# A change to a kernel

A Trainium2 kernel in raw Bass. Each change is traced through the code before it is run; then its result is given, and at the end why.

## The inputs

The reference program's inputs, by name, type and shape:

~~~text
L0_attn_x: float32 [4, 1024, 256]
L0_attn_Wq_down: float32 [256, 1024]
L0_attn_Wk_down: float32 [256, 1024]
L0_attn_Wv_down: float32 [256, 1024]
L0_attn_Wq_up_c: float32 [64, 8]
L0_attn_Wq_up_e: float32 [64, 8]
L0_attn_Wk_up_c: float32 [64, 8]
L0_attn_Wk_up_e: float32 [64, 8]
L0_attn_Wv_up: float32 [64, 16]
L0_attn_Wc: float32 [256, 256]
L0_ffn_router_w: float32 [8, 256]
L0_ffn_router_b: float32 [8]
L0_ffn_temperature: float32 [1]
L0_ffn_wg: float32 [8, 256, 512]
L0_ffn_wp: float32 [8, 256, 512]
L0_ffn_wo: float32 [8, 512, 256]
~~~

## The kernel

This version passes the check below. Parts that the changes do not touch are left out, as marked.

~~~python
import numpy as np
import concourse.bass as bass
from concourse import mybir
from contextlib import ExitStack
from collections import defaultdict
B, T, C, H, L, DH = 4, 1024, 256, 16, 64, 16
N = B * T
E, FF = 8, 512
NU = 16
NB = T // 128
REG = N + 128
ZERO = E * REG
T1, T2 = (2 * b * NB - E + 1 for b in (2, 3))
TB, NT = 2 * (B - 1) * NB + E - 1, 2 * B * NB + E - 1
TC = NT - T2
GROUPS = ((0, 1), (2,), (3,))
GROUP = (0, 0, 1, 2)
WSZ = 2 * FF * 2 + 4 * C
STEPS = [(q, kb) for q in range(2) for kb in range(4 * q + 4)]
ROWS = (0, 2, 4, 6, 1, 5, 3, 7)
BANKS = (([(7, 0, 512, 0)], 28, 1), ([(7, 512, 1024, 0)], 29, 1), ([(6, 0, 512, 0)], 15, 1),
         ([(4, 512, 640, 0), (6, 512, 896, 128)], 11, 4), ([(5, 0, 512, 0)], 23, 1),
         ([(1, 0, 256, 0), (5, 512, 768, 256)], 18, 4), ([(4, 0, 512, 0)], 8, 1), ([(3, 0, 512, 0)], 24, 1),
         ([(0, 0, 128, 0), (2, 0, 384, 128)], 3, 4))
MAXES = [(p, *bank) for p in range(2) for bank in BANKS]
FIRST = [7, 8, 16, 17, *range(7), *range(9, 16)]
EDGE = [n for n, (q, kb) in enumerate(STEPS) if kb >= 4 * q]
# ... lines 28 to 34 stand in the diff
    def __init__(self):
        self.order, self.at, self.count = [], {}, defaultdict(int)
        self.bank, self.before, self.left, self.held, self.turn = {}, {}, [None] * 3, [False] * 3, 0
        self.score = {}
    def mark(self, sem, *key):
        self.count[sem] += 1
        self.at[key] = self.count[sem]
    def add(self, *item):
        self.order.append(item)
# ... lines 44 to 57 left out
class Model:
    def __init__(self):
        self.now = dict(P=0, A=0, D=0, G=0)
# ... lines 61 to 67 left out
    def of(self, *key):
        return self.end.get(key, NEVER)
    def half(self):
        return NEVER if self.open else self.s[-2] if len(self.s) > 1 else 0
# ... lines 72 to 80 left out
def plan():
    p = Plan()
    add, mark, job, emptied, sjob = p.add, p.mark, p.job, p.emptied, p.sjob
    def fold():
# ... lines 85 to 89 left out
        for i in range(3):
            add("we", i)
            job("we", i)
            emptied("D", "we", i)
# ... lines 94 to 97 left out
    def router_weights():
        yield lambda: 0, -30000
        add("rw", 0)
        job("rw0")
        emptied("D", "rw0")
        job("rw1")
        emptied("A", "rw1")
        e = t.run("P", 0, 700)
        t.x.append(t.run("D", e, 200, "rw0"))
        t.x.append(t.run("A", e, 590, "rw1"))
        yield lambda: t.of("rw1"), -20000
        add("rw", 1)
        job("rw2")
        emptied("D", "rw2")
        t.x.append(t.run("D", t.run("P", 0, 500), 600))
    def projections():
        for u in range(NU):
            when = spaced(U * (u - 3) + PROJECT, U * (u - 3) + PROJECT + 800, 4) if u > 2 else spaced(-40000 + 15000 * u, -39000 + 15000 * u, 4)
            for ch in range(2):
                for kt in range(2):
                    yield (lambda: max(t.half(), t.of("xt", u // 4)) if (not u or parts[u - 1] == 2) and at_step(u, 2 + 2 * ch) else NEVER, lambda: 0)[kt], when[2 * ch + kt]
                    add("pj", u, ch, kt)
                    e = t.run("P", (t.half, lambda: 0)[kt](), 860)
                    t.open = not kt
                    if kt == 0:
                        sjob("pj", u, ch)
# ... lines 124 to 126 left out
                    ropes.append((u, ch, 2, max(a, t.of("kq", u - 1) if u else 0) if u < 3 else 0))
    def at_step(u, n):
        return u < 3 or stage[0] >= 24 * (u - 3) + n
    def rotary():
        def due():
# ... lines 132 to 135 left out
            return NEVER
        while True:
            yield due, -50000
            u, ch, phase, ready = ropes.pop(0)
            add("pj", u, ch, phase)
            if phase == 2:
                for part in "ABC":
                    mark("pool_rope", part, u, ch)
                if ch and u % 4 == 1:
                    t.end["xt", u // 4 + 1] = t.now["P"] + 9000
                t.run("D", ready, 720)
# ... lines 147 to 150 left out
            else:
                mark("act_part", "h", u, ch)
                mark("pool_rope", "D", u, ch)
# ... lines 154 to 159 left out
    def stores():
        for u in range(3, NU):
# ... lines 162 to 165 left out
    def values():
        for b in range(B):
            when = spaced(U * (4 * b - 2), U * 4 * b - 1500, 8) if b else spaced(-25000, -24000, 8)
# ... lines 169 to 178 left out
    def maxima():
        for u in range(NU):
            when = spaced(U * (u - 1) - 1500, U * u - 1700, 20) if u else spaced(-10000, -9000, 20)
            for i in range(len(MAXES)):
                n = i if u else FIRST[i]
                yield lambda: max(t.of("kq", u) if u or i > 3 else t.of("half"), t.banks(2) - 250), when[i]
                add("m", u, n)
                segments = MAXES[n][1]
                edges = sum(k1 == (qb + 1) * 128 for qb, _, k1, _ in segments)
                e = t.run("P", max(t.of("kq", u) if u or i > 3 else t.of("half"), t.banks(2) - 250), 50 + 512 * PAIR + 110 * edges)
                for a in range(2):
                    job("m", u, n, a)
                for a in range(2):
                    emptied("D", "m", u, n, a)
                    t.x.append(t.run("D", e, 600))
            add("mm", u)
            t.run("D", 0, 270, "mm", u)
            yield lambda: max(t.of("mm", u), t.banks()), when[19]
            add("mt", u)
            job("mt", u)
            emptied("D", "mt", u)
            d = t.run("D", t.run("P", max(t.of("mm", u), t.banks()), 110), 400)
# ... lines 201 to 207 left out
    def batch_end(b):
        for i in range(5):
            if i < 4:
                add("et", b, i)
                if b < B - 1:
                    sjob("et", b, i)
                else:
                    job("et", b, i)
                    emptied("A", "et", b, i)
# ... lines 217 to 219 left out
            for n in (2 * i - 2, 2 * i - 1):
                add("ep", b, n)
                job("ep", b, n)
                emptied("D", "ep", b, n)
                yield 1.0
        yield from rstd(("e", b, 8))
# ... lines 226 to 229 left out
    def batch_ends():
        for b in range(B - 1):
            when = spaced(U * (4 * b + 4) + 1500, U * (4 * b + 6), 22)
            for i in range(5):
                if i < 4:
                    yield lambda: max(t.of("ot", 4 * b + 3, 1), t.half()), when[3 * i]
                    add("et", b, i)
                    sjob("et", b, i)
                    a = t.run("A", t.run("P", t.half(), 440), 480, "et", b, i)
# ... lines 239 to 241 left out
                for n in (2 * i - 2, 2 * i - 1):
                    yield lambda: max(t.of("et", b, i - 1), t.banks()), when[3 * i - 2 + n % 2]
                    add("ep", b, n)
                    job("ep", b, n)
                    emptied("D", "ep", b, n)
                    t.x.append(t.run("D", t.run("P", t.banks(), 880), 550))
                    t.run("D", 0, 500)
            mark("rs", "rs", "e", b, 8)
            yield lambda: 0 if still() else NEVER, when[13]
            add("rs0", "e", b, 8)
            d = t.run("A", t.run("D", 0, 200), 400) + 800
            yield lambda: d if still() else NEVER, when[13]
            add("rs1", "e", b, 8)
            d = t.run("D", d, 1600)
            gone = later(1)
            yield lambda: d if still() and gone() else NEVER, when[13]
            add("el", b)
            t.run("D", d, 600, "batch", b)
            gone = later(1)
            for i in range(8):
                yield lambda: d if free() and gone() else NEVER, when[14 + i]
                add("en", b, i)
                gone = later(1)
            gone = later(4)
            yield lambda: 0 if gone() else NEVER, 0
            add("xo", b)
    def route(hf):
        for r in range(3):
            for part in "abcdefghi":
                add("r", hf, r, part)
                if part in "abgi":
                    mark("act_fn", "fn", hf, r, part)
                if part in "ab":
                    mark("dve_fn", "fv", hf, r, part)
                if part in "dfh":
                    job("r", hf, r, part)
                if part in "egi":
                    emptied("D", "r", hf, r, chr(ord(part) - 1))
                yield part
        for part in LAST + TABLES[hf]:
            add("r", hf, 3, part)
            if part == "j":
                mark("act_fn", "fn", hf, 3, part)
                mark("dve_fn", "fv", hf, 3, part)
            if part == "n":
                job("r", hf, 3, part)
            if part == "o":
                emptied("D", "r", hf, 3, "n")
            if part == TABLES[-1][-1]:
                add("rows")
            yield part
    def scatter(b, tile=None):
        for i in range(2 * NB):
            if tile:
                add("go", tile[0])
            add("sc", b, NB * b + i // 2, i % 2)
            yield 1
    def weights():
        for u in range(1, 2 * E // 4 + 1):
            yield lambda: 0 if stage[0] >= 24 * u + 10 else NEVER, 0
            for i in range(4 * u - 4, 4 * u):
                add("wi", i)
            for i in range(4):
                yield lambda: 0 if stage[0] >= 24 * u + 16 + (0, 4, 8, 12)[i] else NEVER, 0
                add("wc", 4 * u - 4 + i)
                t.run("G", t.run("A", 0, 600), 1250)
# ... lines 308 to 313 stand in the diff
            add("xl", b)
    def rows():
        for i, when in enumerate(spaced(U, U * 12, FILLS)):
            yield lambda: 0 if stage[0] else NEVER, when
            add("z", i)
    def free():
        return stage[0] >= 24 * 13 + 8 or not 7 <= stage[0] % 24 < 15
    def still():
        return not 7 <= stage[0] % 24 < 16
    def later(n):
        now = stage[0]
        return lambda: stage[0] >= now + n or stage[0] == 24 * NU - 1
    def routes():
        start, gone = U * 9.7, later(0)
        for when in spaced(start, start + U * 3.7, 27 + len(LAST) + len(TABLES[0])):
            yield lambda: t.of("batch", 1) if gone() and still() else NEVER, when
            part = next(parted[0])
            gone = later(2 if part in ("c", "e", "g", "m1") else 1)
        next(parted[0], None)
        t.end["route", 0] = stage[0] + 3
    def last_routes():
        gone = later(0)
        while True:
            yield lambda: t.of("batch", 2) if gone() and stage[0] < 24 * NU - 1 else NEVER, U * 14.2
            if not next(parted[1], None):
                return
            gone = later(1)
    def scatters():
        for b in GROUPS[0]:
            gone, parts = later(0), scatter(b)
            for _ in range(2 * NB):
                yield lambda: 0 if stage[0] >= t.of("route", 0) and gone() and free() or stage[0] == 24 * NU - 1 else NEVER, 0
                next(parts)
                gone = later(1)
            t.end["gone", b] = stage[0] + 6
    def scores():
# ... lines 350 to 357 stand in the diff
                    add("fe", n - 9)
                for pr in range(2):
                    k = 12 * u + n
                    yield lambda: max(t.half(), t.of("v", b), t.of("pv", k - 3) if k > 2 else 0), U * u + BEFORE[n] + pr * PACE[n] / 2
                    add("s", u, n, pr)
                    stage[0] = 24 * u + 2 * n + pr
                    a = t.run("A", t.run("P", t.half(), 20 + w * PAIR, "s", u), 50 + w * 1.667, "e", k)
# ... lines 365 to 371 stand in the diff
                k, g = 12 * u + n, 2 * u + q
                yield lambda: max(t.of("p", k) if t.of("e", k) < NEVER and full(u, n) else NEVER,
                                  t.of("oc", g - 1) if kb == 0 and g else 0,
                                  t.of("ot", *divmod(g - 1, 2)) if kb == 4 * q + 3 and g else 0), U * u + BEFORE[n] + 600
                add("pv", u, n)
                e = t.run("P", t.of("p", k), 60 + width(n) * 1.72, "pv", k)
# ... lines 378 to 382 left out
    def outputs():
        for u in range(NU):
            for q in range(2):
                yield lambda: max(t.of("oc", 2 * u + q), t.banks()), U * u + 2304 * q + 2500
                add("ot", u, q)
                job("ot", u, q)
                emptied("D", "ot", u, q)
                t.x.append(t.run("D", t.run("P", max(t.of("oc", 2 * u + q), t.banks()), 440), 750, "ot", u, q))
    def run(gen):
        for _ in gen:
            pass
    ropes, parts, stage = [], defaultdict(int), [0]
# ... lines 395 to 401 stand in the diff
        heads = [(head[0](), head[1], i) for i, (_, head) in enumerate(streams) if head]
        heads = [h for h in heads if h[0] < NEVER]
        if not heads:
            break
        first = min(h[1] for h in heads if h[1] > -50000) if any(h[1] > -50000 for h in heads) else 0
        soon = [(when, i) for ready, when, i in heads if ready <= t.now["P"] + 40 and when <= first + AHEAD]
        i = min(soon)[1] if soon else min(h for h in heads if h[1] <= first + AHEAD)[2]
        streams[i][1] = next(streams[i][0], None)
    assert all(head is None for i, (_, head) in enumerate(streams) if i != 3 and i != len(streams) - 1)
# ... lines 411 to 418 stand in the diff
            add("co", n)
            mark("act_co" if n % 2 else "dve_co", "co", n)
            if n % 2:
# ... lines 422 to 432 stand in the diff
            next(due, None)
            yield 1
            if n >= 3 and (n - 3) % 8 == 7:
                due = normalised(n - 10, 8)
        yield from due
    def combine_last():
# ... lines 439 to 441 left out
        for n in range(24, 32):
# ... lines 443 to 445 left out
            if n % 4 == 3:
                yield from normalised(n - 3, 4)
    def rest():
        yield from parted[1]
        first = batch_end(B - 1)
        for _ in scatter(2, tile):
# ... lines 452 to 458 stand in the diff
    done = [0, 0]
    def other(j):
        tile[0] = int(j)
        if j < T2:
            while done[0] < EARLY * j:
                done[0] += 1
                next(early, None)
        if j == T1 - 5:
# ... lines 467 to 472 stand in the diff
        return item in p.order
    def turn_x(j):
        add("tx", j)
        job("tx", j)
        emptied("D", "tx", j)
# ... lines 478 to 502 left out
class Queue:
    def __init__(self, e):
        self.e, self.past = e, {}
    def wait_ge(self, sem, value):
        if self.past.get(sem.name, 0) < value:
            self.past[sem.name] = value
            self.e.wait_ge(sem, value)
def program(nc, x, xT, wdT, wup_q, wup_k, wup_v, wc, cst, rope, rwT, rb, temp, wg, wp, wo, xs, ys, xm, wgh, wgl, out):
# ... lines 511 to 516 left out
    order, at = pl_.order, pl_.at
    ctx = ExitStack()
    with ctx:
        def sb(name, shape, dt=f32, c=ctx):
            return c.enter_context(nc.sbuf_tensor(name, shape, dt))
        def sem(name):
            return ctx.enter_context(nc.semaphore(name))
        pe_x, pe_s, pe_pv, pe_up = (sem(n) for n in ("pe_x", "pe_s", "pe_pv", "pe_up"))
        act_x, act_s, act_o, act_part, act_fn, act_ln, act_w, act_relu, act_ca, act_co, act_xh, act_wc = (
            sem("act_" + n) for n in ("x", "s", "o", "part", "fn", "ln", "w", "relu", "ca", "co", "xh", "wc"))
        dve_x, dve_mm, dve_init, dve_we, dve_c, dve_ve, dve_nm, dve_lg, dve_fn, dve_z2, dve_mask, dve_pos, dve_wgt, dve_eid, dve_co, dve_yg, dve_wl, dve_h, dve_swap = (
            sem("dve_" + n) for n in ("x", "mm", "init", "we", "c", "ve", "nm", "lg", "fn", "z2", "mask", "pos",
                                      "wgt", "eid", "co", "yg", "wl", "h", "swap"))
        pool_rope, pool_init, pool_nrm, pool_part, pool_tri = (sem("pool_" + n) for n in ("rope", "init", "nrm", "part", "tri"))
        d_cst, d_c, d_x, d_z, d_fw, d_fl = (sem("d_" + n) for n in ("cst", "c", "x", "z", "fw", "fl"))
        d_w, d_m, d_g, d_one = ([sem(f"d_{n}{i}") for i in range(3)] for n in ("w", "m", "g", "one"))
        d_kq = [[sem(f"d_kq{i}{ch}") for ch in range(2)] for i in range(3)]
        d_xt, d_y = ([sem(f"d_{n}{i}") for i in range(2)] for n in ("xt", "y"))
# ... lines 535 to 541 stand in the diff
        CST = sb("CST", [128, 3, 128])
        ident, upper, ones = (CST[:, i, :] for i in range(3))
        x1 = sb("x1", [128, 16, 256])
        wgt = sb("wgt", [128, 2, 32])
# ... lines 546 to 549 left out
        eidx, erow, zrow = sb("eidx", [1, NT], i32), sb("erow", [1, NT], i32), sb("zrow", [1, E], i32)
        start, used, filled, begun = (sb(n, [128, E]) for n in ("start", "used", "filled", "begun"))
        RT = sb("RT", [128, 8 * NB * E])
        rs = [sb(f"rs{i}", [128, NB]) for i in range(8)]
# ... lines 554 to 566 left out
        WC = sb("WC", [128, 2, C + E])
        xg = sb("xg", [128, 3, C])
# ... lines 569 to 573 left out
        def xt_(n):
            return sb(n, [128, 2, T], c=att)
        def kq_(n):
            return sb(n, [128, 2, 2, T], c=att)
        XT0, V0, yn0 = xt_("XT0"), sb("V0", [128, 8, H, 17], c=att), sb("yn0", [128, 8, C], c=att)
        with ExitStack() as before:
            WD0, WD1 = (sb(f"WD{i}", [128, 8, C], c=before) for i in range(2))
        KQ1 = kq_("KQ1")
        XT1 = xt_("XT1")
        RP = sb("RP", [128, 2, T], c=att)
        WE = sb("WE", [128, 2, 3 * C + E], c=att)
        tr, tq, t1 = (sb(n, [128, 2, 512], c=att) for n in ("tr", "tq", "t1"))
        ph, pl = (n[:, :, :].rearrange("p a t -> p (a t)") for n in (tr, t1))
        with ExitStack() as before:
            WD2, BMF = sb("WD2", [128, 8, C], c=before), sb("BMF", [128, 4, 128], c=before)
# ... lines 589 to 592 left out
        WP = sb("WP", [128, 4, 2, FF], c=att)
        KQ0 = kq_("KQ0")
        with ExitStack() as before:
            FT, WCT = sb("FT", [128, 3, 2, C], c=before), sb("WCT", [128, 2, C], c=before)
        P = sb("P", [128, 2, 3, 2, 512], c=att)
        V1 = sb("V1", [128, 8, H, 17], c=att)
        XT, V, KQ, WD = [XT0, XT1], [V0, V1], [KQ0, KQ1, KQ2], [WD0, WD1, WD2]
        yn = [yn0, yn1[:, :].rearrange("p (i c) -> p i c", i=8)]
        att.close()
        W, WG = sb("W", [128, E * WSZ]), sb("WG", [128, E * 2 * FF])
# ... lines 603 to 609 stand in the diff
            return X[:, pl_.bank[key], :]
        def claim(q, *key):
            was = pl_.before[key]
            if was:
# ... lines 614 to 622 left out
        def scored(*key):
            return pl_.score[key] + 1
# ... lines 625 to 628 left out
        def route_views(hf):
            nb, i0 = len(GROUPS[hf]), NB * GROUPS[hf][0]
            ni = nb * NB
# ... lines 632 to 642 left out
        def parted(q):
            for i in range(4):
                q.wait_ge(d_ws[i], 32 * E // 2)
        def table(j):
            return 1 if j < T1 else 2 if j < T2 else 3
# ... lines 648 to 651 left out
        def rows_of(b):
            if b == 1:
                return WP[:, 0:2, :, :].rearrange("p a k f -> p (a k f)").rearrange("p (i c) -> p i c", c=C)
            return x1[:, (0, 0, 8, 0)[b]:(0, 0, 8, 0)[b] + 8, :]
        def block_of(n):
            return rows_of(n // 8)[:, n % 8, :]
# ... lines 658 to 664 stand in the diff
            return n % 24
        block = ctx.enter_context(nc.Block())
        @block.sync
        def _(e):
# ... lines 669 to 677 left out
            e.dma_start(XT[0][:, :, :], xTv[:, :, 0:T]).then_inc(d_xt[0], 16)
            e.dma_start(RP[:, :, :], rope).then_inc(d_c, 16)
            e.dma_start(WC[:, :, 0:C], wc.rearrange("(k p) n -> p k n", p=128)).then_inc(d_c, 16)
# ... lines 681 to 683 left out
            def keys(u, ch):
                s = u % 3
                if u >= 3:
                    q.wait_ge(pe_s, scored("s", u - 3, 11, 1))
                q.wait_ge(pe_x, at["x", "fold", 2, 1])
                q.wait_ge(pool_rope, at["D", u, ch])
                qo, ko, cs = (ph, ph, pl), (ph, pl, ph), slice(ch * 512, ch * 512 + 512)
                for sl in range(3):
                    for which, src in ((0, qo[sl]), (1, ko[sl])):
                        for h in range(2):
                            e.dma_start(KQ[s][64 * h + 16 * sl:64 * h + 16 * sl + 16, which, :, cs],
                                        src[64 * which + 32 * h:64 * which + 32 * h + 32, cs]).then_inc(d_kq[s][ch], 16)
# ... lines 696 to 704 left out
            for kind, *a in order:
                if kind == "kq":
                    keys(*a)
                elif kind == "mt":
                    u, = a
                    s = u % 3
                    if u >= 3:
                        q.wait_ge(pe_s, scored("s", u - 3, 11, 1))
                    q.wait_ge(dve_x, at["f", "mt", u])
                    for n in range(2):
                        for h in range(2):
                            e.dma_start(KQ[s][64 * h + 48 + n:64 * h + 49 + n, 0, :, :].rearrange("o p (q t) -> o (p q) t", q=8),
                                        mb[16 * h:16 * h + 16, u % 2, n, :]).then_inc(d_m[s], 16)
                elif kind == "xl":
                    b, = a
                    if b == 1:
                        parted(q)
                    elif b == 3:
                        q.wait_ge(d_xo[0], 16)
                        q.wait_ge(d_sc[0], 32 * NB)
                    e.dma_start(rows_of(b), x[b * T:(b + 1) * T, :].rearrange("(i p) c -> p i c", p=128)).then_inc(d_x, 16)
# ... lines 726 to 732 stand in the diff
                        q.wait_ge(d_ws[i % 4], 32 * (i // 4))
                    e.dma_start(WP[:, i % 4, 0, :], wg[i // 2, i % 2 * 128:i % 2 * 128 + 128, :]).then_inc(d_wi[i % 4], 16)
                elif kind == "ws":
                    i, = a
                    q.wait_ge(pool_part, i + 1)
                    for n, to in ((1, wgh), (0, wgl)):
                        e.dma_start(to[i // 2, i % 2 * 128:i % 2 * 128 + 128, :], WP[:, i % 4, n, :]).then_inc(d_ws[i % 4], 16)
                elif kind == "pj" and a[1:] == [1, 2] and a[0] % 4 == 1 and a[0] // 4 < B - 1:
                    b = a[0] // 4 + 1
                    if b >= 2:
                        q.wait_ge(pe_s, scored("pj", 4 * (b - 2) + 3, 1))
                        q.wait_ge(pe_s, scored("v", b - 2, 3))
                    e.dma_start(XT[b % 2][:, :, :], xTv[:, :, b * T:(b + 1) * T]).then_inc(d_xt[b % 2], 16)
                elif kind == "z":
                    i, = a
                    r = (ZERO + 128) // FILLS
# ... lines 749 to 790 stand in the diff
                        q.wait_ge(d_sc[b], 32 * NB)
                    if j >= T2:
                        q.wait_ge(d_z, 16 * (FILLS + E + 1))
                    if j >= 3:
                        q.wait_ge(pe_x, at["x", "tx", j - 3])
                    q.wait_ge(dve_eid, table(j))
                    row = e.value_load(erow[0:1, j:j + 1], min_val=0, max_val=ZERO)
                    e.dma_start(xg[:, j % 3, :], xs[bass.ds(row, 128), :]).then_inc(d_g[j % 3], 16)
                elif kind == "dn":
# ... lines 800 to 802 left out
                    if j > T2:
# ... lines 804 to 806 left out
                elif kind == "co":
                    n, = a
                    if n % 2:
                        q.wait_ge(act_co, at["co", n])
                    else:
# ... lines 812 to 825 stand in the diff
        def _(e):
            q = Queue(e)
            q.wait_ge(d_cst, 32)
            for kind, *a in order:
# ... lines 830 to 865 left out
                elif kind == "pj":
# ... lines 867 to 870 left out
                    b = claim_half(q, "pj", u, ch)
# ... lines 872 to 875 left out
                    if kt:
                        t.then_inc(pe_s, 1)
                elif kind == "v":
# ... lines 879 to 885 left out
                    if h:
                        t.then_inc(pe_s, 1)
                elif kind == "m":
                    u, n = a
                    p, segments, slot, many = MAXES[n]
                    for ch in range(2 if any(qb >= 4 or k1 > 512 for qb, _, k1, _ in segments) else 1):
                        q.wait_ge(d_kq[u % 3][ch], 192 * (u // 3 + 1))
                    q.wait_ge(dve_init, 2)
                    for h in range(2):
                        b = claim(q, "m", u, n, h)
                        rows, both = slice(64 * h, 64 * h + 48), slice(64 * h, 64 * h + 64)
                        for qb, k0, k1, c in segments:
                            c1, edge = c + k1 - k0, k1 == (qb + 1) * 128
                            t = e.matmul(b[:, c:c1], KQ[u % 3][rows, 0, p, qb * 128:qb * 128 + 128].bitcast(f32r),
                                         KQ[u % 3][rows, 1, p, k0:k1].bitcast(f32r), start=True, stop=not edge, skip_group_check=True)
# ... lines 901 to 909 left out
                elif kind == "s":
# ... lines 911 to 914 left out
                    for ch in range(2):
                        q.wait_ge(d_kq[s][ch], 192 * (u // 3 + 1))
                    q.wait_ge(d_m[s], 64 * (u // 3 + 1))
                    q.wait_ge(d_one[s], 64)
                    for h in range(2):
                        rows = slice(64 * h, 64 * h + 50)
                        t = e.matmul(b[:, h, 0:w], KQ[s][rows, 1, pr, kb * 128:kb * 128 + 128].bitcast(f32r),
                                     KQ[s][rows, 0, pr, qh * 512 + off:qh * 512 + 512].bitcast(f32r), start=True, stop=True)
                    t.then_inc(pe_s, 1)
                elif kind == "pv":
# ... lines 925 to 927 left out
                    q.wait_ge(act_s, scored("s", u, n, 1))
                    if n in EDGE:
                        q.wait_ge(pool_tri, 2 * (8 * u + EDGE.index(n) + 1))
                    q.wait_ge(act_s, scored("v", b, 3))
# ... lines 932 to 936 left out
                    t.then_inc(pe_pv, 1)
# ... lines 938 to 944 left out
                elif kind == "et":
                    n, i = a
                    q.wait_ge(dve_x, at["f", "ot", 4 * n + 3, 1])
                    b = claim_half(q, "et", n, i)[:, 0, :] if n < B - 1 else claim(q, "et", n, i)
# ... lines 949 to 952 left out
                    t.then_inc(pe_s if n < B - 1 else pe_x, 1)
                elif kind == "ep":
                    n, i = a
                    b = claim(q, "ep", n, i)
                    if n < B - 1:
                        q.wait_ge(act_s, scored("et", n, i // 2))
                    else:
                        q.wait_ge(act_x, at["f", "et", n, i // 2])
# ... lines 961 to 993 left out
                elif kind == "up":
# ... lines 995 to 999 left out
                    q.wait_ge(dve_eid, table(j))
                    q.wait_ge(d_fw, 24 * 16)
                    q.wait_ge(d_fl, E * 16)
# ... lines 1003 to 1022 left out
                elif kind == "dn":
# ... lines 1024 to 1026 left out
                    q.wait_ge(dve_eid, table(j))
# ... lines 1028 to 1034 left out
        def _(e):
            q = Queue(e)
            e.preload_act_table_set("natural_log_exp_and_others")
            for kind, *a in order:
# ... lines 1039 to 1045 left out
                elif kind == "pj":
                    u, ch, phase = a
                    cs = slice(ch * 512, ch * 512 + 512)
                    if phase == 1:
                        q.wait_ge(pe_s, scored("pj", u, ch))
                        if u:
                            q.wait_ge(pool_rope, at["B", u - 1, ch])
                        e.copy(tq[:, ch, :], half("pj", u, ch)[:, 0, :]).then_inc(act_s, 1)
                    elif phase == 3:
                        q.wait_ge(pool_rope, at["C", u, ch])
                        e.copy(ph[:, cs].bitcast(f32r), t1[:, ch, :]).then_inc(act_part, 1)
                elif kind == "v":
# ... lines 1058 to 1061 left out
                    q.wait_ge(pe_s, scored("v", b, i))
                    q.wait_ge(dve_init, 2)
                    if b >= 2:
                        q.wait_ge(pe_pv, 48 * (b - 1))
# ... lines 1066 to 1068 left out
                elif kind == "s":
# ... lines 1070 to 1072 left out
                    q.wait_ge(pe_s, scored("s", u, n, pr))
                    if g >= 3:
                        q.wait_ge(pe_pv, g - 2)
# ... lines 1076 to 1078 left out
                elif kind == "oc":
                    u, h = a
                    q.wait_ge(pe_pv, 12 * u + (4 if h == 0 else 12))
# ... lines 1082 to 1084 left out
                elif kind == "et":
# ... lines 1086 to 1090 left out
                    if b < B - 1:
                        q.wait_ge(pe_s, scored("et", b, i))
                        e.copy(yT[:, i % 2, :, :, :], half("et", b, i)[:, 0, :].rearrange("p (i k t) -> p i k t", i=2, k=2)).then_inc(act_s, 1)
                    else:
                        q.wait_ge(pe_x, at["x", "et", b, i])
                        e.copy(yT[:, i % 2, :, :, :], bank("et", b, i).rearrange("p (i k t) -> p i k t", i=2, k=2)).then_inc(act_x, 1)
# ... lines 1097 to 1119 left out
                elif kind == "moe":
                    q.wait_ge(pe_pv, 192)
# ... lines 1122 to 1132 left out
                elif kind == "sp":
                    j, = a
                    q.wait_ge(dve_eid, table(j))
# ... lines 1136 to 1139 left out
                    e.copy(WH[:, j % 2, :].bitcast(f32r), W[:, bass.ds(ex * WSZ + 2 * FF, 2 * FF)]).then_inc(act_w, 1)
# ... lines 1141 to 1172 left out
        def _(e):
# ... lines 1174 to 1197 left out
            for kind, *a in order:
# ... lines 1199 to 1217 left out
                elif kind == "rw":
                    q.wait_ge(pe_x, at["x", "rw2"])
                    e.tensor_copy(WC[:, :, C:C + E], bank("rw2")[:, 0:2 * E].rearrange("p (c e) -> p c e", c=2)).then_inc(dve_x, 1)
# ... lines 1221 to 1224 left out
                elif kind == "pj" and a[2] == 2:
                    u, ch, _ = a
                    q.wait_ge(act_s, scored("pj", u, ch))
                    if u:
                        q.wait_ge(d_kq[(u - 1) % 3][ch], 192 * ((u - 1) // 3 + 1))
# ... lines 1230 to 1239 left out
                elif kind == "mm":
                    u, = a
                    q.wait_ge(dve_x, at["f", "m", u, len(MAXES) - 1 if u else FIRST[-1], 1])
# ... lines 1243 to 1249 left out
                elif kind == "mt":
# ... lines 1251 to 1253 left out
                    if u >= 2:
                        q.wait_ge(dve_x, at["f", "mt", u - 2])
                        q.wait_ge(d_m[(u - 2) % 3], 64 * ((u - 2) // 3 + 1))
# ... lines 1257 to 1261 left out
                elif kind == "ot":
# ... lines 1263 to 1270 left out
                    if b >= 2:
                        q.wait_ge(pe_s, scored("et", b - 2, 3))
                    e.tensor_tensor(yn[b % 2][:, h * 4:h * 4 + 4, g * 64:g * 64 + 64].rearrange("p a (h d) -> p a h d", h=4),
                                    v[:, :, :, 0:16], rec[:, :, :].unsqueeze(3).to_broadcast([128, 4, 4, 16]), ALU.mult).then_inc(dve_x, 1)
                elif kind == "ep":
# ... lines 1276 to 1280 left out
                    q.wait_ge(act_s, scored("v", b, 3))
# ... lines 1282 to 1288 left out
                elif kind == "rs0":
# ... lines 1290 to 1293 left out
                    if k > 1:
                        q.wait_ge(dve_nm, k - 1)
                        q.wait_ge(pool_nrm, 8 * min(k - 1, B))
# ... lines 1297 to 1320 left out
                elif kind == "r":
# ... lines 1322 to 1467 left out
                    elif step == "s4":
                        tile_lists(T1, E)
                        linked()
                        e.tensor_copy(eidx[:, 0:T1], cmps[:, 0:T1]).then_inc(dve_eid, 1)
# ... lines 1472 to 1488 left out
                    elif step == "v3":
                        passed(T2 - T1, E, Z[4])
                        tile_rows(T1, T2 - T1, E, jump2[:, 0:E], base)
                    elif step == "v4":
                        tile_lists(T2 - T1, E)
                        linked()
                        e.tensor_copy(eidx[:, T1:T2], cmps[:, 0:T2 - T1]).then_inc(dve_eid, 1)
                        taken(Z[5], Z[3], Z[4], T2 - T1)
# ... lines 1497 to 1518 left out
                    elif step == "u1":
                        passed(TC, 2 * E, upto2[:, :])
                        tile_rows(T2, TC, 2 * E, jump2[:, :], base)
                    elif step == "u2":
# ... lines 1523 to 1527 left out
                        e.tensor_scalar(eidx[:, T2:NT], cmps[:, 0:TC], float(E - 1), None, ALU.min).then_inc(dve_eid, 1)
                elif kind == "moe":
                    q.wait_ge(pe_pv, 192)
# ... lines 1531 to 1535 left out
                elif kind == "sp":
                    j, = a
                    q.wait_ge(dve_eid, table(j))
# ... lines 1539 to 1541 left out
                    e.tensor_tensor(WL[:, j % 2, :].bitcast(f32r), W[:, bass.ds(ex * WSZ + 2 * FF, 2 * FF)], WH[:, j % 2, :],
# ... lines 1543 to 1548 left out
                elif kind == "cw":
                    for b in (range(B - 1), (B - 1,))[a[0]]:
                        q.wait_ge(d_sc[b], 32 * NB)
                elif kind == "ca":
                    n, = a
# ... lines 1554 to 1560 stand in the diff
                    e.scalar_tensor_tensor(out=z, in0=yg[:, s, 1, :], scalar=wgt[:, 1, n:n + 1], in1=z, op0=ALU.mult,
                                           op1=ALU.add).then_inc(dve_yg, 1)
                    q.wait_ge(dve_yg, n + 1)
                    link(e.bn_stats(st6[:, n % 2, :], z))
                    linked()
                    link(e.bn_aggr(mv[:, c, :], st6[:, n % 2, :]))
                elif kind == "co":
                    n, = a
                    if n % 2 == 0:
                        c = column(n)
                        q.wait_ge(dve_nm, normal(n))
                        e.tensor_scalar(again(n), again(n), lnr[1][:, c:c + 1], lnr[3][:, c:c + 1], ALU.mult, ALU.add).then_inc(dve_co, 1)
        @block.gpsimd
        def _(e):
# ... lines 1575 to 1579 left out
            for kind, *a in order:
                if kind == "pj":
                    u, ch, phase = a
                    cs = slice(ch * 512, ch * 512 + 512)
                    if phase == 2:
                        q.wait_ge(act_s, scored("pj", u, ch))
                        q.wait_ge(d_c, 80)
                        if u:
                            q.wait_ge(d_kq[(u - 1) % 3][ch], 192 * ((u - 1) // 3 + 1))
                        e.tensor_tensor(t1[:, ch, :], tq[:, ch, :], RP[:, 0, cs], ALU.mult).then_inc(pool_rope, 1)
                        q.wait_ge(dve_swap, 2 * u + ch + 1)
                        e.tensor_tensor(tr[:, ch, :], tr[:, ch, :], RP[:, 1, cs], ALU.mult).then_inc(pool_rope, 1)
                        q.wait_ge(pool_rope, at["B", u, ch])
                        e.tensor_tensor(t1[:, ch, :], t1[:, ch, :], tr[:, ch, :], ALU.add).then_inc(pool_rope, 1)
                    elif phase == 3:
                        q.wait_ge(act_part, at["h", u, ch])
                        e.tensor_tensor(pl[:, cs].bitcast(f32r), t1[:, ch, :], ph[:, cs], ALU.subtract).then_inc(pool_rope, 1)
                elif kind == "s":
                    u, n, pr = a
                    if n in EDGE:
                        g = 12 * u + n
                        q.wait_ge(act_s, scored("s", u, n, pr))
# ... lines 1602 to 1608 left out
                elif kind == "sc":
                    b, i, s_ = a
                    q.wait_ge(pool_nrm, NB * (b + 1))
                    q.wait_ge(dve_pos, 2 * GROUP[b] + 2)
                    e.indirect_dma_start(out=xs, out_offset=bass.IndirectOffsetOnAxis(ap=posi[:, s_, i:i + 1], axis=0),
                                         in_=block_of(i), in_offset=None).then_inc(d_sc[b], 16)
                elif kind == "go":
                    if a[0] > 0:
                        q.wait_ge(pe_up, 2 * a[0])
                elif kind == "rows":
                    q.wait_ge(pe_x, at["x", "et", B - 1, 3])
                    e.memset(yn1[:, 0:C], 0.0).then_inc(pool_init, 1)
                elif kind == "moe":
                    q.wait_ge(pe_pv, 192)
# ... lines 1623 to 1640 left out
_OUT = ((B, T, C), "float32")
def kernel(**inputs):
    import concourse.bacc as bacc
    from concourse.bass_utils import run_bass_kernel_spmd
# ... lines 1645 to 1649 left out
    later = [np.where(p[None, :] > r64 + 64 * i, -3.0e38, 0.0) for i in range(2)]
    cst = np.stack([np.eye(128), np.where(p[:, None] < p[None, :], 1.0, 0.0), np.ones((128, 128)), *sel, *later], 1).astype(np.float32)
    inv = (1.0 / np.float32(10000.0) ** (np.arange(0, 8, 2, dtype=np.float32) / np.float32(8))).astype(np.float32)
    fr = np.arange(T, dtype=np.float32)[:, None] * inv[None, :]
    cos, sin = (f(np.concatenate([fr, fr], 1)).astype(np.float32).T for f in (np.cos, np.sin))
    rope = np.zeros((16, 2, T), np.float32)
# ... lines 1656 to 1661 left out
    x = a["L0_attn_x"].reshape(N, C)
    wdT = np.stack([a[f"L0_attn_W{n}_down"].T for n in "qkv"])
    arrays = {
        "x": c(x), "xT": c(x.T), "wdT": c(wdT),
# ... lines 1666 to 1668 left out
        "rwT": c(a["L0_ffn_router_w"].T), "rb": c(a["L0_ffn_router_b"]), "temp": c(a["L0_ffn_temperature"]),
        "wg": c(a["L0_ffn_wg"]), "wp": c(a["L0_ffn_wp"]), "wo": c(a["L0_ffn_wo"]),
    }
    nc = bacc.Bacc("TRN2", target_bir_lowering=False, num_devices=1)
    f32 = mybir.dt.float32
    aps = {k: nc.dram_tensor(k, v.shape, f32, kind="ExternalInput").ap() for k, v in arrays.items()}
    for n in ("xs", "ys"):
# ... lines 1676 to 1682 stand in the diff
    return r.results[0]["out"].reshape(_OUT[0])
~~~

## The check

Each version is built for the chip and then run in the instruction-level simulator with its race detector on. The run must end, and the outputs must be finite and agree with the reference within bounds. A version can fail by a data race, a semaphore race, a deadlock, NaN or inf, wrong values, a read of memory that it has not written, or a refusal by the build. The simulator fills memory that was never written with NaN and refuses most reads of bytes that still belong to an earlier tile.

## Change 1, to the kernel above

~~~diff
--- before.py
+++ after.py
@@ -28,7 +28,7 @@
 NEVER, LATE, U, AHEAD, PAIR = 1 << 60, 200, 4608, 3000, 0.55
 LANDS, PROJECT, MARGIN = 7000, 100, 1000
 FILLS = 128
-EARLY = 2.35
+EARLY = 2.95
 LAST = ["j", "k", "k1", "k2", "l", "l1", "m", "m1", "n", "o", "p", "p1", "q0", "q1"]
 TABLES = (["s", "s1", "s2", "s3", "s4"], ["v", "v1", "v2", "v3", "v4"], ["t", "t1", "u", "u1", "u2"])
 class Plan:
@@ -308,6 +308,14 @@
             yield lambda: 0 if stage[0] >= 24 * (u + 1) + 7 else NEVER, 0
             for i in range(4 * u - 4, 4 * u):
                 add("ws", i)
+    def weight_loads():
+        gone = later(0)
+        for when, pieces in ((24 * 12 + 3, (0, 1)), (24 * 12 + 14, (2, 3)), (24 * 13 + 2, (4, 5)), (24 * 13 + 10, range(11, 18)),
+                             (24 * 14 + 2, range(6, 11)), (24 * 15 + 1, range(18, 24)), (24 * 15 + 3, range(24, 28))):
+            for i in pieces:
+                yield lambda: 0 if stage[0] >= when and gone() and (i < 4 or t.of("et", 2, 3) < NEVER) and (i < 24 or t.of("gone", 1) < NEVER) else NEVER, 0
+                add("fw", i)
+                gone = later(2)
     def residuals():
         for b in range(B):
             yield lambda: 0 if stage[0] >= 24 * min(4 * b + 3, 14) + 10 and (b < 3 or t.of("gone", 0) <= stage[0]) else NEVER, 0
@@ -350,8 +358,6 @@
         for u in range(NU):
             yield lambda: max(t.of("kq", u), t.of("m", u)), U * u
             b = u // 4
-            if u >= 14:
-                add("fw", u)
             for n in range(12):
                 w = width(n)
                 if u == 15 and n > 8:
@@ -365,7 +371,8 @@
                     sjob("s", u, n, pr)
                     t.s.append(a)
                     t.end["p", k] = t.run("G", a, 410) if n in EDGE else a
-        add("fw", NU)
+        for i in range(28, 32):
+            add("fw", i)
     def products():
         for u in range(NU):
             for n, (q, kb) in enumerate(STEPS):
@@ -395,7 +402,7 @@
     parted = [route(hf) for hf in range(len(GROUPS))]
     fold()
     streams = [[g, None] for g in (scores(), products(), outputs(), rotary(), stores(), projections(), maxima(), values(), batch_ends(),
-                                   router_weights(), rows(), routes(), scatters(), weights(), residuals(), last_routes())]
+                                   router_weights(), rows(), routes(), scatters(), weights(), residuals(), weight_loads(), last_routes())]
     for stream in streams:
         stream[1] = next(stream[0])
     while True:
@@ -411,8 +418,8 @@
     add("moe")
     def weighted(n):
         add("ca", n)
-        if n + 4 < 24:
-            add("cx", n + 4)
+        if n >= 11 and n % 2 and (n + 3) // 2 < 12:
+            add("cx", (n + 3) // 2)
     def normalised(n0, size):
         yield from rstd(("c", n0, size))
         for n in range(n0, n0 + size):
@@ -422,11 +429,10 @@
                 yield 1
     def combine():
         add("cw", 0)
-        for n in range(4):
-            add("cx", n)
         due = iter(())
         for n in range(24 + 3):
             if n < 24:
+                add("go", tile[0])
                 add("cg", n)
             if n >= 3:
                 weighted(n - 3)
@@ -452,7 +458,11 @@
             next(first)
             yield 1
         yield from first
-        yield from parted[2]
+        for part in parted[2]:
+            yield part
+            if part in ("c", "e", "g", "m1"):
+                yield
+                yield
         yield from scatter(3, tile)
     tile = [0]
     early, late = rest(), combine()
@@ -467,6 +477,8 @@
             assert add_ed("r", 1, 3, "v4") and add_ed("sc", 2, 23, 1)
         if j == T2 - 5:
             assert add_ed("rows") and add_ed("sc", 3, 31, 1)
+        if j in range(T2 + 1, T2 + 15, 2):
+            add("cx", (j - T2 - 1) // 2)
         if j >= TB + 2:
             next(late, None)
     def add_ed(*item):
@@ -535,7 +547,7 @@
         d_sc = [sem(f"d_sc{i}") for i in range(B)]
         d_cb, d_wi, d_ws = ([sem(f"d_{n}{i}") for i in range(4)] for n in ("cb", "wi", "ws"))
         d_xo = [sem(f"d_xo{i}") for i in range(B - 1)]
-        d_cx, d_o = ([sem(f"d_{n}{i}") for i in range(8)] for n in ("cx", "o"))
+        d_cx, d_o = [sem(f"d_cx{i}") for i in range(4)], [sem(f"d_o{i}") for i in range(8)]
         S = [ctx.enter_context(nc.psum_tensor(f"S{i}", [128, 2, 512], f32)) for i in range(2)]
         O = ctx.enter_context(nc.psum_tensor("O", [128, 512], f32))
         X = ctx.enter_context(nc.psum_tensor("X", [128, 3, 512], f32))
@@ -603,7 +615,7 @@
         WH, WL = sb("WH", [128, 2, 2 * FF]), sb("WL", [128, 2, 2 * FF])
         xh, xl = sb("xh", [128, 2, 2, 128]), sb("xl", [128, 2, 2, 128])
         hh, hT = sb("hh", [128, 2, FF]), sb("hT", [128, 2, 4, 128])
-        xe = sb("xe", [128, 7, 256])
+        xe = sb("xe", [128, 6, 256])
         yt = ot[:, :].rearrange("p (a c) -> p a c", a=2)
         yg = yn1[:, :].rearrange("p (a s c) -> p a s c", a=4, s=2)
         def bank(*key):
@@ -658,7 +670,10 @@
         def again(n):
             if n >= 24:
                 return block_of(n)
-            return x1[:, 8 + n % 15, :] if n % 15 < 8 else xe[:, n % 15 - 8, :]
+            return pair_of(n // 2)[:, n % 2, :]
+        def pair_of(k):
+            i = 2 * (k % 7)
+            return x1[:, 8 + i:10 + i, :] if i < 8 else xe[:, i - 8:i - 6, :]
         def normal(n):
             return at["rs", "c", n // 8 * 8 if n < 24 else n // 4 * 4, 8 if n < 24 else 4]
         def column(n):
@@ -726,7 +741,7 @@
                 elif kind == "xo":
                     b, = a
                     q.wait_ge(pool_nrm, NB * (b + 1))
-                    e.dma_start(xm[b * T:(b + 1) * T, :].rearrange("(i p) c -> p i c", p=128), rows_of(b)).then_inc(d_xo[b], 16)
+                    e.dma_start(xm[b], rows_of(b)).then_inc(d_xo[b], 16)
                 elif kind == "wi":
                     i, = a
                     if i >= 4:
@@ -749,42 +764,49 @@
                     e.dma_start(ys[i * r:i * r + r, :], x[0:r, :]).then_inc(d_z, 16)
                 elif kind == "rows":
                     q.wait_ge(pool_init, 4)
-                    q.wait_ge(dve_eid, 2)
+                    q.wait_ge(dve_eid, 3)
                     zt = yn1[:, 0:C]
                     e.dma_start(xs[ZERO:ZERO + 128, :], zt).then_inc(d_z, 16)
                     for i in range(E):
                         row = e.value_load(zrow[0:1, i:i + 1], min_val=0, max_val=ZERO - 128)
                         e.dma_start(xs[bass.ds(row, 128), :], zt).then_inc(d_z, 16)
-                elif kind == "fw" and a[0] == NU:
-                    q.wait_ge(pe_s, scored("s", 15, 11, 1))
-                    for i in range(4, E):
-                        e.dma_start(WG[:, i * 1024:i * 1024 + 1024].rearrange("p (k f) -> p k f", f=FF),
-                                    wgl[i].rearrange("(k p) f -> p k f", p=128)).then_inc(d_fl, 16)
                 elif kind == "fw":
-                    u, = a
+                    i, = a
                     parted(q)
-                    q.wait_ge(pe_s, scored("s", u - 1, 11, 1))
-                    q.wait_ge(pe_s, scored("pj", 15, 1))
-                    q.wait_ge(pe_s, scored("v", 3, 3))
-                    q.wait_ge(pe_s, scored("et", 2, 3))
-                    q.wait_ge(pe_pv, 12 * 12)
-                    q.wait_ge(pool_rope, at["D", 15, 1])
-                    for ch in range(2):
-                        q.wait_ge(d_kq[0][ch], 192 * 6)
-                    if u == 15:
-                        q.wait_ge(pe_x, at["x", "m", 15, len(MAXES) - 1, 1])
-                        q.wait_ge(d_m[0], 64 * 6)
-                    for i in range(*((0, 18), (18, 24))[u - 14]):
+                    if i < 2:
+                        q.wait_ge(pe_s, scored("pj", 11, 1))
+                        q.wait_ge(pe_s, scored("v", 2, 3))
+                    elif i < 11:
+                        q.wait_ge(pe_pv, 12 * 12)
+                        if i >= 4:
+                            q.wait_ge(pe_s, scored("et", 2, 3))
+                        if i >= 6:
+                            q.wait_ge(pe_s, scored("s", 13, 11, 1))
+                    elif i < 24:
+                        if i >= 18:
+                            q.wait_ge(pe_s, scored("s", 14, 11, 1))
+                        if i >= 22:
+                            q.wait_ge(pe_x, at["x", "m", 15, len(MAXES) - 1, 1])
+                            q.wait_ge(d_m[0], 64 * 6)
+                    elif i < 28:
+                        q.wait_ge(dve_eid, 1)
+                        q.wait_ge(d_xo[1], 16)
+                        q.wait_ge(d_sc[1], 32 * NB)
+                    else:
+                        q.wait_ge(pe_s, scored("s", 15, 11, 1))
+                    if 10 <= i <= 18:
+                        q.wait_ge(pe_s, scored("pj", 15, 1))
+                        q.wait_ge(pe_s, scored("v", 3, 3))
+                        q.wait_ge(pool_rope, at["D", 15, 1])
+                        for ch in range(2):
+                            q.wait_ge(d_kq[0][ch], 192 * 6)
+                    if i < 24:
                         src, w = ((wgh, FF), (wp, FF), (wo, C))[i % 3]
                         e.dma_start(W[:, i * 1024:i * 1024 + 1024].rearrange("p (k f) -> p k f", f=w),
                                     src[i // 3].rearrange("(k p) f -> p k f", p=128)).then_inc(d_fw, 16)
-                    if u == 15:
-                        q.wait_ge(dve_eid, 1)
-                        q.wait_ge(d_xo[1], 16)
-                        q.wait_ge(d_sc[1], 32 * NB)
-                        for i in range(4):
-                            e.dma_start(WG[:, i * 1024:i * 1024 + 1024].rearrange("p (k f) -> p k f", f=FF),
-                                        wgl[i].rearrange("(k p) f -> p k f", p=128)).then_inc(d_fl, 16)
+                    else:
+                        e.dma_start(WG[:, (i - 24) * 1024:(i - 23) * 1024].rearrange("p (k f) -> p k f", f=FF),
+                                    wgl[i - 24].rearrange("(k p) f -> p k f", p=128)).then_inc(d_fl, 16)
                 elif kind == "fe":
                     j, = a
                     for b in ((0, 1), (2,), (3,))[table(j) - 1]:
@@ -812,14 +834,15 @@
                         q.wait_ge(dve_co, at["co", n])
                     e.dma_start(out[n * 128:(n + 1) * 128, :], again(n)).then_inc(d_o[n % 8], 16)
                 elif kind == "cx":
-                    n, = a
+                    k, = a
                     for b in range(B - 1):
                         q.wait_ge(d_xo[b], 16)
                     q.wait_ge(d_sc[2], 32 * NB)
                     q.wait_ge(pe_pv, 192)
-                    if n >= 15:
-                        q.wait_ge(d_o[(n - 15) % 8], 16 * ((n - 15) // 8 + 1))
-                    e.dma_start(again(n), xm[n * 128:(n + 1) * 128, :]).then_inc(d_cx[n % 8], 16)
+                    for n in (2 * k - 14, 2 * k - 13) if k >= 7 else ():
+                        q.wait_ge(d_o[n % 8], 16 * (n // 8 + 1))
+                    i = 2 * k % 8
+                    e.dma_start(pair_of(k), xm[k // 4, :, i:i + 2, :]).then_inc(d_cx[k % 4], 16)
             for i in range(8):
                 q.wait_ge(d_o[i], 16 * 4)
         @block.tensor
@@ -1554,7 +1577,7 @@
                     z, s, c = again(n), n % 4, column(n)
                     q.wait_ge(act_ca, n + 1)
                     if n < 24:
-                        q.wait_ge(d_cx[n % 8], 16 * (n // 8 + 1))
+                        q.wait_ge(d_cx[n // 2 % 4], 16 * (n // 8 + 1))
                     linked()
                     link(e.scalar_tensor_tensor(out=z, in0=z, scalar=2.0, in1=yg[:, s, 0, :], op0=ALU.mult, op1=ALU.add))
                     linked()
@@ -1676,7 +1699,7 @@
         aps[n] = nc.dram_tensor(n, (ZERO + 128, C), f32, kind="Internal").ap()
     for n in ("wgh", "wgl"):
         aps[n] = nc.dram_tensor(n, (E, C, FF), f32, kind="Internal").ap()
-    aps["xm"] = nc.dram_tensor("xm", ((B - 1) * T, C), f32, kind="Internal").ap()
+    aps["xm"] = nc.dram_tensor("xm", (B - 1, 128, NB, C), f32, kind="Internal").ap()
     aps["out"] = nc.dram_tensor("out", (N, C), f32, kind="ExternalOutput").ap()
     program(nc, **aps)
     r = run_bass_kernel_spmd(nc, [arrays], core_ids=[0])
~~~

### Trace

1. The diff hunk by hunk.
- `EARLY` 2.35 to 2.95 changes how fast `rest()` is drained.
- `weight_loads()` is new: it issues `fw` 0..27 one by one. `scores()` loses `fw` u and adds `fw` 28..31.
- `streams` gains one entry before `last_routes()`.
- `weighted` adds `cx` k=(n+3)//2 for odd n>=11 while k<12. `combine` drops the first four `cx` and adds `go`.
- `rest()` gets two extra yields after parts c, e, g and m1.
- `other(j)` adds `cx` 0..6 at j=T2+1, T2+3, and so on.
- `d_cx` shrinks from 8 to 4 semaphores, and `xe` from 7 to 6 rows. `again`/`pair_of` now make 7 pairs.
- `xm` becomes (B-1,128,NB,C), and `xo` and `cx` use that shape.
- `rows` waits `dve_eid` 3. The `fw` waits are rewritten per piece.
- `ca` waits `d_cx[n // 2 % 4]`.

2. Constants: NB=8, T1=25, T2=41, TB=55, NT=71. In `rest()`, part names c, e, g occur 3 times each and m1 once, so 10 parts add 20 yields. The old drain by j=T2-5=36 was ceil(84.6)=85 steps and is now ceil(106.2)=107, which is 22 more. The assertion on `sc 3 31 1` keeps its margin. At j=20 the count rises from 47 to 59 with no added yields before `sc 2 23 1`.

3. Stream bookkeeping. Does the assert on `len(streams) - 1` still exempt the right stream? `last_routes()` is still last. `weight_loads` has 28 pieces with gaps of 2 stages. Its last groups start at 361 and 363, and stage 383 releases `later`. `t.of("gone", 1)` is set by `scatters`, which also may finish at 383. The generator can exhaust.

4. Does W land on live buffers? In floats: XT0 0..2048, V0 ..4224, yn0 ..6272, KQ1 ..10368, XT1 ..12416, RP ..14464, WE ..16016, tr/tq/t1 ..19088. Each piece is 1024 floats.
- Pieces 0,1 (XT0) wait for `pj 11` and `v 2`, its last readers.
- Pieces 2,3 (V0) wait for `pe_pv` 144. Pieces 4,5 add `et 2 3` for yn0.
- Pieces 6..10 wait for `s 13`, the last use of KQ1. Piece 10 (10240..11264) also touches XT1, and `10 <= i <= 18` covers that.
- Pieces 11..18 cover XT1, RP, WE and the rope buffers, with `pool_rope` D 15 and `d_kq[0]` 1152.
- Pieces 18.. add `s 14`, and 22,23 add the last `m 15` and `d_m[0]`. The allocations of lines 589 to 592 are left out.
- WG pieces 24..27 wait for `d_xo[1]` and `d_sc[1]`, and 28..31 for `s 15`.

No printed overlap is left unguarded.

5. Can SP block on a later item of its own queue? `fw 11` at stage 322 needs `kq 15`, which itself waits for `s 12 11 1` (stage 311). The lines of `stores()` that place it are left out, so this stays open. `fw 2` needs pv 143. `scores` at stage 302 already required pv of k-3 = 148, so that pv is earlier in the order.

6. `rows`: the wait for 3 is met by `u2`, whose `r` item is added before `rows`. It only strengthens the old wait.

7. Pair buffers. `pair_of(k)` with k%7 in 0..3 uses x1 rows 8..15; 4..6 use xe rows 0..5, so 6 rows suffice. x1 rows 8..15 hold batch 2, and `cx` waits `d_xo[2]` and `d_sc[2]` 256. The xm slice `xm[k // 4, :, i:i + 2, :]` with i=2k%8 selects blocks 2k and 2k+1: k=0 gives 0,1, k=5 gives batch 1 rows 2,3, and k=11 gives batch 2 rows 6,7. Shapes [128,2,256] match on both sides.

8. Reuse and deadlock on `d_o`. `cx 7` comes with `weighted(11)` at iteration 14 and needs `co 0` and `co 1`. `normalised(0,8)` starts after iteration 10 and adds two `co` per yield. The old `cx 15` stood at the same place and needed `co 0`; `co 1` shares its step because the yield is under `if n % 2`. The later ones need `co` 2,3 then 4,5 and 6,7, added at one pair per iteration. `cx 11` at `weighted(19)` needs `co 8` and `co 9`, placed as the old `cx 23` needed. This closes without a cycle.

9. Counts on `d_cx`. Pair k increments `d_cx[k % 4]` by 16. Block n waits `d_cx[n // 2 % 4]` for 16*(n//8+1) = 16*(k//4+1). The totals agree: n=0 waits 16, n=8 waits 32, n=23 waits `d_cx[3]` for 48.

10. Can another increment meet that total? `cx` k is issued at j=42,44,46,48,50,52,54 for k=0..6. `late` starts at j>=TB+2=57, and `weighted(0)` comes at its fourth step, j=58.5. So SP has `cx 0` and `cx 4` on `d_cx[0]` before DVE reaches `q.wait_ge(d_cx[0], 16)` for ca 0. Pairs 1/5 and 2/6 do the same on `d_cx[1]` and `d_cx[2]`.

11. Is `cx 0` complete before `cx 4` is issued? The waits in `cx` are `d_xo[b]`, `d_sc[2]` and `pe_pv`, all about earlier work; the `d_o` loop is empty for k<7. The printed waits on `d_cx` are in `ca`, and the first is at j=58.5. The `fe` items between them wait for PE tiles. Does the queue order them? The Trainium skill's DMA page states that completion is not FIFO per issuing engine, and that two in-flight DMAs sharing one semaphore can satisfy the earlier threshold before the earlier data has landed. Nothing in `cx` itself closes this: value 16 may contain increments of `cx 4`.

12. The old code against this. It had 8 semaphores, and `cx n+4` was emitted after `ca n`, so `cx 8` followed `ca 4` in the order and SP's intervening waits could order it after ca 0's wait. Early issue of seven pairs over four semaphores removes that separation. The later reuse is sound: `cx 8` waits for `d_o` of blocks 2 and 3, and DVE reaches `co 2` only after ca 8.

13. Weighing. The pair `cx 0`/`cx 4` against ca 0's wait for 16 is likely unordered on every schedule, since `cx 4` itself has no wait on `d_cx`. The same gap could leave ca 0's read of x1 unordered with the `cx 0` write, but its root would be the ambiguous wait. The open `kq 15` placement is only possible. The forecast is that the race detector reports a semaphore race on `d_cx`.

Verdict before the run: it fails with a semaphore race (chance of passing: 14 in 100).

### Result

The version passed the check. It also gave the right result on a Trainium2 chip.

## Why change 1 passed

A near version failed with a data race:

~~~text
RaceCondition: Single-core race (core 0)
READ(zrow) without proper synchronization with prior op WRITE(zrow) which is DVE instruction #1261, but this READ is only synchronized with DVE instructions through #1260.
Prior Instruction I-21891 : DVE TensorCopy out=[dt.int32@zrow_set:[[8, 1], [1, 8]]] in=[dt.float32@used_set:[[8, 1], [1, 8]]]  update:S[dve_c]++1
Current Instruction I-1764 :  SP TensorLoad out=[R[SP_tmp_load_zrow_1763]] in=[dt.int32@zrow_set:[[8, 1], [1, 1]]] 
~~~

From that version to this one:

~~~diff
--- before.py
+++ after.py
@@ -765,5 +765,5 @@
                 elif kind == "rows":
                     q.wait_ge(pool_init, 4)
-                    q.wait_ge(dve_eid, 2)
+                    q.wait_ge(dve_eid, 3)
                     zt = yn1[:, 0:C]
                     e.dma_start(xs[ZERO:ZERO + 128, :], zt).then_inc(d_z, 16)
~~~

The place that could most easily have broken is `rows`. SP reads `zrow` there with `e.value_load(zrow[0:1, i:i + 1], ...)`, and DVE writes it.

The near version differs only in `q.wait_ge(dve_eid, 2)`. Its message names the pair: the DVE TensorCopy I-21891 from `used` into `zrow`, instruction #1261, and the SP TensorLoad I-1764, ordered only through #1260. The wait for `dve_eid` 2, raised by the `eidx` copy in "v4", together with SP's other waits, therefore reaches at most the instruction before the write.

This version waits for 3. The third increment is on the "u2" write of `eidx`. `route` puts that part in the order just before `add("rows")`. DVE is strict FIFO, so an increment after the write covers it. The write's own place is not printed; that it lies before this write of `eidx` is inferred from the pass.

The rule, from the message: a read needs synchronization reaching the writing instruction itself.

The starting kernel passes with 2. Likely other SP waits covered the write there, such as `fe`'s `pe_x` wait, reached through DVE's bank releases. `EARLY = 2.95` and the added yields move `rows` relative to the tiles. Which wait it was is not shown by any run.

The trace in hindsight. Step 6 visited the deciding line and passed over it: "It only strengthens the old wait." That is true, but the step never asked who writes `zrow`, or whether the re-paced order still needed 2 or 3. Three `dve_eid` increments are printed, and `rows` follows the last part, so 3 was visibly the count covering the whole table work.

Steps 11 and 13 turned a skill-page hazard into the forecast of a checker report, and that forecast was false. Their count holds: `cx 0` and `cx 4` share `d_cx[0]`. The Trainium skill's DMA page warns about two DMAs in flight that share one semaphore. The simulator reported nothing. Both DMAs are issued by SP; likely a wait in the lines left out separates them. The chip run gave the right result but does not prove the order.

Step 12's claim that the old schedule separated such pairs was not shown by a completion wait.

To carry over. When a change re-paces work interleaved across engines, recheck each cross-engine register load for a wait whose increment comes at or after the write. Two DMAs in flight together that share a semaphore are a chip hazard by the skill page, even from one queue, for a wait that takes less than their total.
